# A change to a kernel

A Trainium2 kernel in raw Bass. Each change is traced through the code before it is run; then its result is given, and at the end why.

## The inputs

From the reference program:

~~~python
kernel_name = 'mk_dlrm_tower_d1_rec_r8_2c91ea'
~~~

The reference program's inputs, by name, type and shape:

~~~text
dense_ctx: float32 [1024, 16]
ids: int32 [1024, 32]
tbl_0: float32 [1250, 16]
tbl_1: float32 [125000, 16]
tbl_2: float32 [1000, 16]
tbl_3: float32 [125000, 16]
tbl_4: float32 [1000, 16]
tbl_5: float32 [12500, 16]
tbl_6: float32 [1250, 16]
tbl_7: float32 [1000, 16]
tbl_8: float32 [1000, 16]
tbl_9: float32 [125000, 16]
tbl_10: float32 [1000, 16]
tbl_11: float32 [1000, 16]
tbl_12: float32 [1250, 16]
tbl_13: float32 [125000, 16]
tbl_14: float32 [1000, 16]
tbl_15: float32 [12500, 16]
tbl_16: float32 [125000, 16]
tbl_17: float32 [1000, 16]
tbl_18: float32 [1250, 16]
tbl_19: float32 [125000, 16]
tbl_20: float32 [12500, 16]
tbl_21: float32 [1000, 16]
tbl_22: float32 [1250, 16]
tbl_23: float32 [12500, 16]
tbl_24: float32 [12500, 16]
tbl_25: float32 [125000, 16]
tbl_26: float32 [1000, 16]
tbl_27: float32 [1000, 16]
tbl_28: float32 [1000, 16]
tbl_29: float32 [1250, 16]
tbl_30: float32 [12500, 16]
tbl_31: float32 [12500, 16]
W_top1: float32 [208, 512]
b_top1: float32 [512]
W_top2: float32 [512, 256]
b_top2: float32 [256]
W_top3: float32 [256, 1]
L0_rec_W0: float32 [32, 32, 64]
L0_rec_W1: float32 [32, 64, 64]
L0_rec_W2: float32 [32, 64, 64]
~~~

## The kernel

This version passes the check below.

~~~python
import concourse.bass as bass
from concourse import mybir
from contextlib import ExitStack
COPIES = "CCCCDABDABDABDABCDABCDABCDABCD"
LIST_PARTS = ((0, 16, 0, 5, 3, 4), (0, 16, 1, 16, 4, 4), (0, 16, 0, 18, 4, 3), (0, 8, 1, 0, 1, 4), (8, 8, 1, 4, 3, 4))
LAYER0_TILES = (0, 1, 2, 3, 4)
MATES = 104
def field_of(copy):
    return 8 * "ABCD".index(COPIES[copy // 8]) + copy % 8
def cin_tower_kernel(nc, dense_t, ids, table, first_row, w_top1, b_top1, w_top2, b_top2, w_top3,
                     w0_in, w0_swapped_in, w1_in, w2_in, y_out):
    fp32, i32 = mybir.dt.float32, mybir.dt.int32
    ALU, ACT = mybir.AluOpType, mybir.ActivationFunctionType
    P = 128
    _, PERIODS, GATHERS = ids.shape
    FIELDS = len(first_row)
    EMB = table.shape[1]
    HID = w1_in.shape[2]
    CTX, BATCH = dense_t.shape
    TOP1, TOP2 = w_top1.shape[1], w_top2.shape[1]
    BT = BATCH // PERIODS
    HALF = 512
    PART = HALF // 2
    N = 2 * HALF
    DH = EMB // 2
    QUAD = P // FIELDS
    PAIR = 2
    EMBS = 2
    TILES = FIELDS // QUAD
    STEPS = 2 * TILES
    UNITS = 2
    QUADS = TILES // UNITS
    SUBS = 2 * PERIODS
    L0 = len(LAYER0_TILES)
    RING0 = 5
    GROUPS = [(0, 4), (4, 4)]
    FIRST = [(0, 2), (2, 2), (4, 1), (5, 3)]
    BUFFERS = 3
    LISTS = 3
    RING = 5
    YV, FIELD = 96, 96
    LENGTH = 8 * len(COPIES)
    LAST = PERIODS - 1
    def streams(j):
        if j == 0:
            return [(1, 0), (1, 1)]
        if j == SUBS - 1:
            return [(2, j - 1), (2, j)]
        return [(1, j + 1), (2, j - 1)]
    def slot_of(layer, s):
        return max(s - 1, 0) if layer == 1 else min(s + 1, SUBS - 1)
    def vector_units(j):
        a, b = streams(j)
        if 1 <= j < SUBS - 1:
            a, b = b, a
        if j == 1:
            return [(*stream, half, u) for half in range(2) for stream in (a, b) for u in range(UNITS)]
        if j == SUBS - 1:
            return [(*stream, half, u) for stream in (a, b) for half in range(2) for u in range(UNITS)]
        return [(*stream, half, u) for half in range(2) for u in range(UNITS) for stream in (a, b)]
    MADE = [unit for j in range(SUBS) for unit in vector_units(j)]
    def made(layer, s, half, u):
        return MADE.index((layer, s, half, u)) + 1
    def pairs_of(j, half, u):
        return 2 * UNITS * j + UNITS * half + u + 1
    def taken(layer, s, half, u):
        j = slot_of(layer, s)
        return pairs_of(j, half, u) if j < SUBS - 1 else made(layer, s, half, u) - pairs_of(j, 0, 0) + 1
    FIELDS_AT = {(0, 3): 2}
    SUM0 = {}
    for q in range(3, PERIODS):
        FIELDS_AT[2 * q - 5, 3] = q
    for q in range(2, PERIODS):
        SUM0[2 * q - 2, 0] = [(k, q) for k in range(3)]
        SUM0[2 * q - 2, 1] = [(k, q) for k in range(3, L0)]
    STRETCH = GATHERS // 4
    def stretches(q):
        if q < 2:
            return [(0, GATHERS, 0)]
        if q == 2:
            return [(0, 9, 0), (9, 4, pairs_of(0, 0, 0)), (13, 3, pairs_of(0, 0, 1))]
        if q == 3:
            return [(0, 5, pairs_of(0, 1, 0)), (5, 5, pairs_of(0, 1, 1))]
        return [(0, 5, 0), (5, 5, pairs_of(2, 1, 0)), (10, 6, pairs_of(3, 0, 0))]
    Y_FIRST = 13
    TOWER = [(0, 4), (4, 4), (8, 4), (12, 2), (14, 2)]
    TOWER_AT = {(11, 1): (0, 0), (13, 1): (0, 1), (15, 1): (0, 2), (17, 1): (0, 3),
                (19, 1): (1, 0), (21, 1): (1, 1), (23, 1): (1, 2), (25, 1): (1, 3),
                (27, 1): (2, 0), (29, 0): (2, 1), (29, 2): (2, 2), (30, 0): (2, 3),
                (30, 1): (3, 0), (31, 0): (3, 1)}
    def top1_stages(g):
        return 2 if TOWER[g][1] == 4 else 1
    def stages(g):
        return top1_stages(g) + 2
    def stages_before(g):
        return sum(stages(a) for a in range(g))
    def on_vector(q):
        return q < 2
    def made_before(q, k, vector):
        return sum(on_vector(a) == vector for a in range(q + 1) for b in range(L0) if (a, b) < (q, k))
    def slot(q, t):
        return q % BUFFERS * TILES + t
    def wait_for(eng, sem, value):
        if value > 0:
            eng.wait_ge(sem, value)
    with ExitStack() as ctx:
        def sb(name, shape, dt=fp32):
            return ctx.enter_context(nc.sbuf_tensor(name, shape, dt))
        def ps(name, shape):
            return ctx.enter_context(nc.psum_tensor(name, shape, fp32))
        def sem(name):
            return ctx.enter_context(nc.semaphore(name))
        w0 = sb("w0", [P, L0, HID])
        w1 = sb("w1", [P, STEPS, HID])
        w2 = sb("w2", [P, STEPS, HID])
        t1a = sb("t1a", [P, TOP1])
        t1b_yv = sb("t1b_yv", [P, TOP1])
        t1b, yv = t1b_yv[0:HID + CTX, :], t1b_yv[YV:YV + 1, :]
        t2 = sb("t2", [P, TOP1 // P, TOP2])
        t3 = sb("t3", [P, TOP2 // P])
        b1 = sb("b1", [P, TOP1 // P])
        b2 = sb("b2", [P, TOP2 // P])
        ident = sb("ident", [P, P])
        idx = sb("idx", [P, PERIODS, GATHERS], i32)
        emb = [sb(f"emb{n}", [P, GATHERS * EMB]) for n in range(EMBS)]
        rows = sb("rows", [P, BUFFERS * TILES, N])
        mates = sb("mates", [P, N])
        prod0 = sb("prod0", [P, RING0, N])
        prod = sb("prod", [P, RING, QUADS, HALF])
        base = prod0[:, 0, 0:GATHERS].bitcast(i32)
        zin12 = [sb(f"zin12{n}", [P, N]) for n in range(2)]
        zin3 = sb("zin3", [P, N])
        za = sb("za", [P, BATCH])
        zb_field = sb("zb_field", [P, N])
        zb, field = zb_field[0:HID + CTX, :], zb_field[FIELD:FIELD + FIELDS, :]
        zc = [sb(f"zc{n}", [P, BT]) for n in range(2)]
        h1 = sb("h1", [P, TOP1 // P, 4 * BT])
        h2 = sb("h2", [P, TOP2 // P, 4 * BT])
        w3_row, b2_row = mates[:, 0:TOP2], mates[0:1, TOP2:2 * TOP2]
        ones, y_last = mates[0:1, HALF:HALF + P], mates[:, HALF + P:HALF + P + 1]
        w0_swapped = h1[:, :, :].rearrange("p m b -> p (m b)")[:, 0:L0 * HID].rearrange("p (t k) -> p t k", k=HID)
        x1 = [ps(f"x1{n}", [P, HALF]) for n in "ab"]
        x2 = [ps(f"x2{n}", [P, HALF]) for n in "ab"]
        acc = [ps(f"acc{n}", [P, HALF]) for n in "ab"]
        acc0 = ps("acc0", [P, HALF])
        spread = ps("spread", [P, HALF])
        tower = spread
        top2_last, y_row = acc[1], x1[1][0:1, 0:P]
        field_dram = nc.dram_tensor("field_dram", [LISTS, LENGTH, N], fp32, kind="Internal").ap()
        s_w0, s_w0sum, s_w12 = sem("s_w0"), sem("s_w0sum"), sem("s_w12")
        s_top, s_ctx = sem("s_top"), sem("s_ctx")
        s_idx, s_base, s_at = sem("s_idx"), sem("s_base"), sem("s_at")
        s_ident0, s_ident = sem("s_ident0"), sem("s_ident")
        s_gather = [sem(f"s_gather{n}") for n in range(EMBS)]
        s_turned, s_field, s_listed = sem("s_turned"), sem("s_field"), sem("s_listed")
        s_mates = sem("s_mates")
        s_rows = [sem(f"s_rows{g}") for g in range(len(GROUPS))]
        s_first = [sem(f"s_first{t}") for t in range(len(FIRST))]
        s_prod0v, s_prod0p = sem("s_prod0v"), sem("s_prod0p")
        s_prod, s_used = sem("s_prod"), sem("s_used")
        s_l0 = sem("s_l0")
        s_x1 = [sem(f"s_x1{n}") for n in "ab"]
        s_x2 = [sem(f"s_x2{n}") for n in "ab"]
        s_z1, s_z2, s_z3 = sem("s_z1"), sem("s_z2"), sem("s_z3")
        s_eight, s_four, s_half12, s_half3 = sem("s_eight"), sem("s_four"), sem("s_half12"), sem("s_half3")
        s_za, s_zb, s_zc = sem("s_za"), sem("s_zb"), sem("s_zc")
        s_tower, s_act, s_y = sem("s_tower"), sem("s_act"), sem("s_y")
        s_wide, s_ones, s_z3v = sem("s_wide"), sem("s_ones"), sem("s_z3v")
        s_last1, s_last_h1, s_last2 = sem("s_last1"), sem("s_last_h1"), sem("s_last2")
        s_last3, s_last_row, s_last_y = sem("s_last3"), sem("s_last_row"), sem("s_last_y")
        def tower_cols(g):
            first, count = TOWER[g]
            return slice(first * BT, (first + count) * BT)
        def y_of(g):
            at = tower_cols(g).start % TOP1
            return yv[:, at:at + TOWER[g][1] * BT]
        def third(p):
            upper = p % 2 if p < LAST - 1 else LAST - p
            return slice(upper * HID, (upper + 1) * HID)
        def sums_alone(s):
            return acc0 if s % 2 else acc[1]
        def last_group(g):
            return g == len(TOWER) - 1
        def top1_sums(g, j):
            width = TOWER[g][1] * BT
            return (x1[0], acc[0], *x2)[j][:, 0:width] if last_group(g) else tower[:, j * width:(j + 1) * width]
        def x_of(layer, s):
            return x2 if (layer, s) == (1, 1) else x1 if layer == 1 or s == SUBS - 1 else x2
        block = ctx.enter_context(nc.Block())
        @block.sync
        def _(sp):
            def list_fields(q):
                sp.wait_ge(s_field, q + 1)
                if q >= LISTS:
                    sp.wait_ge(s_prod, made(1, 2 * (q - LISTS), 0, UNITS - 1))
                for j, count, half, first, step, times in LIST_PARTS:
                    to = bass.AP(field_dram.tensor, (q % LISTS * LENGTH + first * 8) * N,
                                 [[HALF, 2 * count], [step * 8 * N, times], [1, HALF]])
                    part = bass.AP(zb_field[:, :].tensor, (FIELD + 2 * j) * N + half * HALF,
                                   [[N, 2 * count], [0, times], [1, HALF]])
                    sp.dma_start(to, part).then_inc(s_listed, 16)
                sp.wait_ge(s_listed, (q + 1) * len(LIST_PARTS) * 16)
            def mates_in(q):
                wait_for(sp, s_prod0v, made_before(q, 0, True))
                wait_for(sp, s_prod0p, made_before(q, 0, False))
                part = bass.AP(field_dram.tensor, (q % LISTS * LENGTH + MATES) * N, [[N, P], [1, N]])
                sp.dma_start(mates[:, :], part).then_inc(s_mates, 16)
            def spread_rows(q, t, count, done):
                part = bass.AP(field_dram.tensor, (q % LISTS * LENGTH + t) * N, [[N, P], [1, count * N]])
                to = slot(q, t)
                sp.dma_start(rows[:, to:to + count, :], part).then_inc(done, 16)
            def rows_in(q, g):
                t, count = GROUPS[g]
                if q >= BUFFERS:
                    sp.wait_ge(s_prod, made(2, 2 * (q - BUFFERS) + 1, 1, g))
                wait_for(sp, s_rows[g], (q - 1) * 16)
                spread_rows(q, t, count, s_rows[g])
            def y_send(g):
                if last_group(g):
                    sp.wait_ge(s_last_y, 1)
                else:
                    sp.wait_ge(s_act, stages_before(g + 1))
                sp.dma_start(y_out[tower_cols(g), :].rearrange("b o -> o b"), y_of(g)).then_inc(s_y, 16)
            sp.dma_start(idx[:, :, :], ids).then_inc(s_idx, 16)
            sp.dma_start(w0[:, :, :], w0_in).then_inc(s_w0, 16)
            sp.dma_start(w0_swapped, w0_swapped_in).then_inc(s_w0, 16)
            for w, w_in in ((w1, w1_in), (w2, w2_in)):
                sp.dma_start(w[:, :, :], w_in).then_inc(s_w12, 16)
            sp.dma_start(t1a[:, :], w_top1[0:P, :]).then_inc(s_top, 16)
            sp.dma_start(t1b[:, :], w_top1[P:, :]).then_inc(s_top, 16)
            sp.dma_start(t2[:, :, :], w_top2.rearrange("(t p) n -> p t n", p=P)).then_inc(s_top, 16)
            sp.dma_start(t3[:, :], w_top3.rearrange("(t p) o -> p (t o)", p=P),
                         allow_slow_non_contiguous=True).then_inc(s_top, 16)
            sp.dma_start(b1[:, :], b_top1.rearrange("(t p) -> p t", p=P),
                         allow_slow_non_contiguous=True).then_inc(s_top, 16)
            sp.dma_start(b2[:, :], b_top2.rearrange("(t p) -> p t", p=P),
                         allow_slow_non_contiguous=True).then_inc(s_top, 16)
            sp.dma_start(zb[HID:HID + CTX, :], dense_t).then_inc(s_ctx, 16)
            list_fields(0)
            mates_in(0)
            for g, (t, count) in enumerate(FIRST):
                spread_rows(0, t, count, s_first[g])
            for q in range(1, PERIODS):
                list_fields(q)
                mates_in(q)
                for g in range(len(GROUPS)):
                    rows_in(q, g)
                if q == Y_FIRST:
                    y_send(0)
                    sp.wait_ge(s_y, 16)
            sp.wait_ge(s_prod0p, (PERIODS - 2) * L0)
            sp.dma_start(w3_row, bass.AP(w_top3.tensor, w_top3.offset, [[0, P], [1, TOP2]])).then_inc(s_wide, 16)
            sp.dma_start(b2_row, b_top2.rearrange("(o n) -> o n", o=1)).then_inc(s_wide, 16)
            y_send(1)
            sp.wait_ge(s_y, 32)
            for g in range(2, len(TOWER)):
                y_send(g)
            sp.wait_ge(s_y, len(TOWER) * 16)
        @block.gpsimd
        def _(pool):
            nc.gpsimd.memset(ident[:, :], 0.0).then_inc(s_ident0, 1)
            pool.wait_ge(s_ident0, 1)
            nc.gpsimd.affine_select(out=ident[:, :], in_=ident[:, :], compare_op=ALU.not_equal, fill=1.0,
                                    base=0, pattern=[[-1, P]], channel_multiplier=1).then_inc(s_ident, 1)
            def gather(q, first, count):
                if q >= PERIODS:
                    return
                if first == 0:
                    wait_for(pool, s_turned, q - EMBS + 1)
                for j in range(first, first + count):
                    pool.indirect_dma_start(
                        out=emb[q % EMBS][:, j * EMB:(j + 1) * EMB], out_offset=None, in_=table,
                        in_offset=bass.IndirectOffsetOnAxis(ap=idx[:, q, j:j + 1], axis=0)
                    ).then_inc(s_gather[q % EMBS], 16)
            def gather_early(q):
                for first, count, pairs in stretches(q):
                    wait_for(pool, s_used, pairs)
                    gather(q, first, count)
            def product0(q, k):
                t = LAYER0_TILES[k]
                if k == 0:
                    pool.wait_ge(s_mates, (q + 1) * 16)
                for g, (start, _) in enumerate(GROUPS):
                    if t == start:
                        pool.wait_ge(s_rows[g], q * 16)
                wait_for(pool, s_l0, q * L0 + k - RING0 + 1)
                nc.gpsimd.tensor_tensor(prod0[:, (q * L0 + k) % RING0, :], rows[:, slot(q, t), :], mates[:, :],
                                        ALU.mult).then_inc(s_prod0p, 1)
            def add_halves(z, n, done):
                by_d = z.rearrange("k (b d) -> k b d", d=EMB)
                nc.gpsimd.tensor_tensor(by_d[:, :, 0:DH], by_d[:, :, 0:DH], by_d[:, :, DH:EMB], ALU.add).then_inc(s_eight, 1)
                pool.wait_ge(s_eight, n)
                nc.gpsimd.tensor_tensor(by_d[:, :, 0:QUAD], by_d[:, :, 0:QUAD], by_d[:, :, QUAD:DH], ALU.add).then_inc(s_four, 1)
                pool.wait_ge(s_four, n)
                nc.gpsimd.tensor_tensor(by_d[:, :, 0:PAIR], by_d[:, :, 0:PAIR], by_d[:, :, PAIR:QUAD], ALU.add).then_inc(done, 1)
            def halve12(p):
                pool.wait_ge(s_z1, p + 1)
                pool.wait_ge(s_z2, 2 * p + 2)
                add_halves(zin12[p % 2][:, :], p + p // 2 + 1, s_half12)
            def halve3(p):
                pool.wait_ge(s_z3, 2 * p + 2)
                if p == LAST - 1:
                    pool.wait_ge(s_half12, PERIODS)
                    add_halves(zin3[third(p), :], PERIODS + p // 2 + 1, s_half3)
                else:
                    add_halves(zin3[:, :], p + p // 2 + 2, s_half3)
            pool.wait_ge(s_at, 1)
            gather_early(0)
            pool.wait_ge(s_turned, 1)
            gather_early(1)
            pool.wait_ge(s_l0, L0)
            gather_early(2)
            gather_early(3)
            halve12(0)
            gather(3, 10, 2)
            gather(3, 3 * STRETCH, STRETCH)
            for k in range(L0):
                product0(2, k)
            gather_early(4)
            for q in range(3, PERIODS):
                for k in range(3):
                    product0(q, k)
                gather(q + 2, 0, STRETCH)
                for k in range(3, L0):
                    product0(q, k)
                gather(q + 2, STRETCH, STRETCH)
                halve12(q - 2)
                gather(q + 2, 2 * STRETCH, STRETCH)
                if q % 2 == 1:
                    halve3(q - 2)
                gather(q + 2, 3 * STRETCH, STRETCH)
            halve12(LAST - 1)
            pool.wait_ge(s_prod0p, (PERIODS - 2) * L0)
            nc.gpsimd.memset(ones, 1.0).then_inc(s_ones, 1)
            halve12(LAST)
            halve3(LAST - 1)
        @block.vector
        def _(dve):
            for f, row in enumerate(first_row):
                part = slice(f // GATHERS * BT, (f // GATHERS + 1) * BT)
                last = nc.vector.memset(base[part, f % GATHERS:f % GATHERS + 1], row)
            last.then_inc(s_base, 1)
            dve.wait_ge(s_base, 1)
            dve.wait_ge(s_idx, 16)
            base_row = base.rearrange("q (o j) -> q o j", o=1).to_broadcast([P, PERIODS, GATHERS])
            nc.vector.tensor_tensor(idx[:, :, :], idx[:, :, :], base_row, ALU.add).then_inc(s_at, 1)
            dve.wait_ge(s_w0, 32)
            nc.vector.tensor_tensor(w0[:, :, :], w0[:, :, :], w0_swapped, ALU.add).then_inc(s_w0sum, 1)
            def rows_wait(q, t):
                if q == 0:
                    for g, (start, _) in enumerate(FIRST):
                        if t == start:
                            dve.wait_ge(s_first[g], 16)
                else:
                    for g, (start, _) in enumerate(GROUPS):
                        if t == start:
                            dve.wait_ge(s_rows[g], q * 16)
            def product0(q, k):
                t = LAYER0_TILES[k]
                if k == 0:
                    dve.wait_ge(s_mates, (q + 1) * 16)
                rows_wait(q, t)
                wait_for(dve, s_l0, q * L0 + k - RING0 + 1)
                nc.vector.tensor_tensor(prod0[:, (q * L0 + k) % RING0, :], rows[:, slot(q, t), :], mates[:, :],
                                        ALU.mult).then_inc(s_prod0v, 1)
            def outer(layer, s, half, u):
                n = made(layer, s, half, u) - 1
                q, c = s // 2, s % 2
                if (layer, half, c) == (1, 0, 0):
                    for t in range(QUADS * u, QUADS * (u + 1)):
                        rows_wait(q, t)
                if u == 0:
                    dve.wait_ge((s_x1 if layer == 1 else s_x2)[half], s + 1)
                if n >= RING:
                    dve.wait_ge(s_used, taken(*MADE[n - RING]))
                at = slot(q, QUADS * u)
                parts = 2 if n == len(MADE) - 1 else 1
                count = QUADS // parts
                xs = x_of(layer, s)[half][:, :].rearrange("q (o n) -> q o n", o=1).to_broadcast([P, count, HALF])
                for t in range(0, QUADS, count):
                    nc.vector.tensor_tensor(prod[:, n % RING, t:t + count, :],
                                            rows[:, at + t:at + t + count, c * HALF:(c + 1) * HALF], xs,
                                            ALU.mult).then_inc(s_prod, 1)
            def sum_d(to, z, count, done):
                nc.vector.tensor_reduce(to[:, :], z[:, :].rearrange("k (b d) -> k b d", d=EMB)[:, :, 0:count],
                                        mybir.AxisListType.X, ALU.add).then_inc(done, 1)
            def sum12(p):
                dve.wait_ge(s_half12, p + 1)
                sum_d(za[:, p * BT:(p + 1) * BT], zin12[p % 2], PAIR, s_za)
            def sum3(p):
                if p < LAST:
                    dve.wait_ge(s_half3, (p + 1) // 2 if p < LAST - 1 else PERIODS // 2)
                if p < LAST - 1:
                    wait_for(dve, s_zb, p - 3)
                    sum_d(zc[p // 2 % 2], zin3, PAIR, s_zc)
                elif p == LAST - 1:
                    wait_for(dve, s_zb, p - 2)
                    sum_d(zc[p // 2 % 2][third(p), :], zin3[third(p), :], PAIR, s_zc)
                else:
                    s, by_d = 2 * p + 1, zin3[third(p), :].rearrange("k (b d) -> k d b", d=EMB)
                    dve.wait_ge(s_used, taken(2, s, 1, UNITS - 1))
                    nc.vector.tensor_scalar_max(by_d[:, DH:DH + DH // 2, :],
                                                sums_alone(s)[0:HID, 0:PART].rearrange("k (d b) -> k d b", b=BT),
                                                0.0).then_inc(s_z3v, 1)
                    dve.wait_ge(s_z3, 2 * p + 2)
                    dve.wait_ge(s_z3v, 1)
                    sum_d(zb[0:HID, p * BT:(p + 1) * BT], zin3[third(p), :], EMB, s_zb)
            for k in range(L0):
                product0(0, k)
            for j in range(SUBS):
                for i, unit in enumerate(vector_units(j)):
                    outer(*unit)
                    if j % 2 == 1:
                        if i == 2 and j > 1:
                            sum12(j // 2 - 1)
                        if i == 5 and j == SUBS - 1:
                            sum12(LAST)
                        if i == 6 and j > 1 and (j % 4 == 1 or j == SUBS - 1):
                            sum3(j // 2 - 1)
                if j == 0:
                    for k in range(L0):
                        product0(1, k)
            sum3(LAST)
            dve.wait_ge(s_wide, 32)
            dve.wait_ge(s_last2, 1)
            nc.vector.scalar_tensor_tensor(w3_row, top2_last[:, 0:TOP2], 0.0, w3_row, ALU.max, ALU.mult,
                                           accum_out=y_last).then_inc(s_last3, 1)
        @block.tensor
        def _(pe):
            def turn_fields(q, towers):
                wait_for(pe, s_field, q)
                wait_for(pe, s_act, towers)
                pe.wait_ge(s_gather[q % EMBS], (q // EMBS + 1) * GATHERS * 16)
                by_d = emb[q % EMBS][:, :].rearrange("b (n d) -> b d n", d=DH)
                for d in range(DH):
                    part = slice(d % QUAD * FIELDS, (d % QUAD + 1) * FIELDS)
                    mm = nc.tensor.matmul(spread[part, d // QUAD * P:(d // QUAD + 1) * P], by_d[:, d, :], ident[:, :],
                                          start=True, stop=True)
                mm.then_inc(s_turned, 1)
            def contract(to, w, operand, first, last):
                for c in range(2):
                    mm = nc.tensor.matmul(to[c * HID:(c + 1) * HID, :], w, operand[:, c * HALF:(c + 1) * HALF],
                                          start=first, stop=last)
                return mm
            def keep_busy(to, times):
                for _ in range(times):
                    nc.tensor.matmul(to, w1[:, 0:2, :].rearrange("p s k -> p (s k)"),
                                     w2[:, 0:TILES, :].rearrange("p s k -> p (s k)"), start=True, stop=True)
            def layer0(k, q):
                if on_vector(q):
                    pe.wait_ge(s_prod0v, made_before(q, k, True) + 1)
                else:
                    pe.wait_ge(s_prod0p, made_before(q, k, False) + 1)
                if k == 0:
                    wait_for(pe, s_x1[1], 2 * q)
                    wait_for(pe, s_z1, q)
                contract(acc0, w0[:, k, :], prod0[:, (q * L0 + k) % RING0, :], k == 0, k == L0 - 1).then_inc(s_l0, 1)
            def outer(j, half, u):
                units = [(*stream, half, u) for stream in streams(j)]
                pe.wait_ge(s_prod, max(made(*unit) for unit in units))
                if (half, u) == (0, 0) and j >= 2:
                    pe.wait_ge(s_x2[1], j)
                for i in range(QUADS):
                    step = half * TILES + QUADS * u + i
                    for side, (layer, s, _, _) in enumerate(units):
                        mm = nc.tensor.matmul(acc[j % 2][side * HID:(side + 1) * HID, :],
                                              (w1 if layer == 1 else w2)[:, step, :],
                                              prod[:, (made(layer, s, half, u) - 1) % RING, i, :],
                                              start=(step == 0), stop=(step == STEPS - 1))
                mm.then_inc(s_used, 1)
            def outer_alone(s, half, u):
                n = made(2, s, half, u) - 1
                pe.wait_ge(s_prod, n + 1)
                if (half, u) == (0, 0):
                    if s % 2 == 0:
                        pe.wait_ge(s_x2[1], SUBS - 1)
                    else:
                        pe.wait_ge(s_z1, PERIODS)
                for i in range(QUADS):
                    step = half * TILES + QUADS * u + i
                    if n == len(MADE) - 1 and i == QUADS // 2:
                        pe.wait_ge(s_prod, n + 2)
                    for c in range(2):
                        mm = nc.tensor.matmul(sums_alone(s)[c * HID:(c + 1) * HID, 0:PART],
                                              w2[:, step, :], prod[:, n % RING, i, c * PART:(c + 1) * PART],
                                              start=(step == 0), stop=(step == STEPS - 1))
                mm.then_inc(s_used, 1)
            def tower_step(g, stage, fields):
                first, count = TOWER[g]
                width = count * BT
                cols = tower_cols(g)
                parts = TOP1 // P // top1_stages(g)
                wait_for(pe, s_act, stages_before(g) + stage)
                pe.wait_ge(s_field, fields)
                if stage < top1_stages(g):
                    m = [slice((parts * stage + j) * P, (parts * stage + j + 1) * P) for j in range(parts)]
                    pe.wait_ge(s_za, first + count)
                    pe.wait_ge(s_zb, first + count)
                    for j in range(parts):
                        nc.tensor.matmul(top1_sums(g, j), t1a[:, m[j]], za[:, cols], start=True, stop=False)
                        mm = nc.tensor.matmul(top1_sums(g, j), t1b[:, m[j]], zb[:, cols], start=False, stop=True)
                elif stage == top1_stages(g):
                    for j in range(TOP2 // P):
                        for k in range(TOP1 // P):
                            mm = nc.tensor.matmul(tower[:, j * width:(j + 1) * width], t2[:, k, j * P:(j + 1) * P],
                                                  h1[:, k, 0:width], start=(k == 0), stop=(k == TOP1 // P - 1))
                else:
                    for k in range(TOP2 // P):
                        mm = nc.tensor.matmul(tower[0:1, 0:width], t3[:, k:k + 1], h2[:, k, 0:width],
                                              start=(k == 0), stop=(k == TOP2 // P - 1))
                mm.then_inc(s_tower, 1)
            def last_tower(g, fields):
                first, count = TOWER[g]
                cols = tower_cols(g)
                m = [slice(j * P, (j + 1) * P) for j in range(TOP1 // P)]
                pe.wait_ge(s_za, first + count)
                pe.wait_ge(s_z2, SUBS)
                pe.wait_ge(s_z3, SUBS - 2)
                for j in range(TOP1 // P):
                    nc.tensor.matmul(top1_sums(g, j), t1a[:, m[j]], za[:, cols], start=True, stop=False)
                pe.wait_ge(s_z3, SUBS - 1)
                pe.wait_ge(s_wide, 32)
                pe.wait_ge(s_ones, 1)
                nc.tensor.matmul(top2_last[:, 0:TOP2], ones, b2_row, start=True, stop=False)
                pe.wait_ge(s_zb, first + count)
                for j in range(TOP1 // P):
                    nc.tensor.matmul(top1_sums(g, j), t1b[:, m[j]], zb[:, cols], start=False,
                                     stop=True).then_inc(s_last1, 1)
                for k in range(TOP1 // P):
                    pe.wait_ge(s_last_h1, k + 1)
                    mm = nc.tensor.matmul(top2_last[:, 0:TOP2], h1[:, k, 0:count * BT], t2[:, k, :], start=False,
                                          stop=(k == TOP1 // P - 1))
                mm.then_inc(s_last2, 1)
                tower_step(g - 1, 2, fields)
                pe.wait_ge(s_last3, 1)
                nc.tensor.matmul(y_row, y_last, ident[:, :], start=True, stop=True).then_inc(s_last_row, 1)
            pe.wait_ge(s_ident, 1)
            turn_fields(0, 0)
            pe.wait_ge(s_w12, 32)
            pe.wait_ge(s_listed, len(LIST_PARTS) * 16)
            keep_busy(acc[1][:, :], 5)
            pe.wait_ge(s_w0sum, 1)
            for k in range(L0):
                layer0(k, 0)
            turn_fields(1, 0)
            keep_busy(acc[1][:, :], 5)
            pe.wait_ge(s_top, 6 * 16)
            pe.wait_ge(s_ctx, 16)
            towers, turned = 0, 2
            for j in range(SUBS):
                for i in range(2 * UNITS if j < SUBS - 1 else 4 * UNITS):
                    if j < SUBS - 1:
                        outer(j, i // UNITS, i % UNITS)
                    else:
                        outer_alone(*vector_units(j)[i][1:])
                    if (j, i) == (0, 2 * UNITS - 1):
                        for k in range(L0):
                            layer0(k, 1)
                    if (j, i) in TOWER_AT:
                        g, stage = TOWER_AT[j, i]
                        tower_step(g, stage, turned)
                        towers += 1
                    if (j, i) in FIELDS_AT:
                        turn_fields(FIELDS_AT[j, i], towers)
                        turned += 1
                    if (j, i) == (0, 2 * UNITS - 1):
                        keep_busy(acc[1][:, :], 5)
                    if (j, i) == (1, UNITS - 1):
                        pe.wait_ge(s_field, turned)
                        keep_busy(spread[:, :], 3)
                    for k, q in SUM0.get((j, i), []):
                        layer0(k, q)
            last_tower(len(TOWER) - 1, turned)
        @block.scalar
        def _(act):
            def fields_out(q):
                act.wait_ge(s_turned, q + 1)
                wait_for(act, s_listed, q * len(LIST_PARTS) * 16)
                by_d = field[:, :].rearrange("n (f g d b) -> n d g f b", f=2, g=DH // QUAD, b=BT)
                turned = spread[:, 0:2 * P].rearrange("q (g f b) -> q g f b", f=2, b=BT)
                for d in range(QUAD):
                    last = nc.scalar.activation(by_d[:, d, :, :, :], turned[d * FIELDS:(d + 1) * FIELDS, :, :, :], ACT.Copy)
                last.then_inc(s_field, 1)
            def relu_twice(to, src, done):
                for h in range(2):
                    last = nc.scalar.activation(to[h * HID:(h + 1) * HID, :], src, ACT.Relu)
                last.then_inc(done, 1)
            def relu_changed_over(to, src, done):
                for block in range(P // FIELDS):
                    of = (block + 1) % 2 * FIELDS
                    last = nc.scalar.activation(to[block * FIELDS:(block + 1) * FIELDS, :], src[of:of + FIELDS, :],
                                                ACT.Relu)
                last.then_inc(done, 1)
            def relu_by_d(to, src, c, count):
                by_d = to.rearrange("k (b d) -> k d b", d=EMB)
                return nc.scalar.activation(by_d[:, c * count:(c + 1) * count, :], src.rearrange("k (d b) -> k d b", b=BT),
                                            ACT.Relu)
            def layer0_of(s):
                return acc0[s % 2 * HID:(s % 2 + 1) * HID, :]
            def stream_of(layer, s):
                j = slot_of(layer, s)
                side = streams(j).index((layer, s))
                return acc[j % 2][side * HID:(side + 1) * HID, :]
            def input1(s, half):
                if s >= 2:
                    act.wait_ge(s_prod, made(1, 0 if s == 2 else s - 1, half, UNITS - 1))
                if half == 0:
                    act.wait_ge(s_l0, (s // 2 + 1) * L0)
                    relu_twice(x_of(1, s)[0], layer0_of(s), s_x1[0])
                else:
                    relu_changed_over(x_of(1, s)[1], layer0_of(s), s_x1[1])
            def input2(s, half):
                act.wait_ge(s_used, taken(1, s, 1, UNITS - 1))
                last = (1, 1) if s == 0 else (1, s) if s == SUBS - 1 else (2, s - 1)
                act.wait_ge(s_prod, made(*last, half, UNITS - 1))
                if half == 0:
                    relu_twice(x_of(2, s)[0], stream_of(1, s), s_x2[0])
                else:
                    relu_changed_over(x_of(2, s)[1], stream_of(1, s), s_x2[1])
            def z1(q):
                if q >= 2:
                    act.wait_ge(s_za, q - 1)
                for c in range(2):
                    last = relu_by_d(zin12[q % 2][0:HID, :], layer0_of(2 * q + c), c, DH)
                last.then_inc(s_z1, 1)
            def z2(s):
                act.wait_ge(s_used, taken(1, s, 1, UNITS - 1))
                relu_by_d(zin12[s // 2 % 2][HID:P, :], stream_of(1, s), s % 2, DH).then_inc(s_z2, 1)
            def z3(s):
                act.wait_ge(s_used, taken(2, s, 1, UNITS - 1))
                wait_for(act, s_zc, s // 4)
                if slot_of(2, s) < SUBS - 1:
                    last = relu_by_d(zin3[third(s // 2), :], stream_of(2, s), s % 2, DH)
                else:
                    for c in range(2) if s < SUBS - 1 else (1,):
                        last = relu_by_d(zin3[third(s // 2), :], sums_alone(s)[c * HID:(c + 1) * HID, 0:PART], s % 2 * 2 + c, DH // 2)
                last.then_inc(s_z3, 1)
            def zb_out(periods):
                act.wait_ge(s_zc, periods[-1] // 2 + 1)
                for p in periods:
                    nc.scalar.activation(zb[0:HID, p * BT:(p + 1) * BT], zc[p // 2 % 2][third(p), :],
                                         ACT.Copy).then_inc(s_zb, 1)
            def tower_step(g, stage):
                width = TOWER[g][1] * BT
                parts = TOP1 // P // top1_stages(g)
                act.wait_ge(s_tower, stages_before(g) + stage + 1)
                if stage == stages(g) - 1 and g >= 2:
                    act.wait_ge(s_y, 16 if g == 2 else 32)
                if stage < top1_stages(g):
                    for j in range(parts):
                        m = parts * stage + j
                        done = nc.scalar.activation(h1[:, m, 0:width], top1_sums(g, j), ACT.Relu,
                                                    bias=b1[:, m:m + 1])
                elif stage == top1_stages(g):
                    for j in range(TOP2 // P):
                        done = nc.scalar.activation(h2[:, j, 0:width], tower[:, j * width:(j + 1) * width], ACT.Relu,
                                                    bias=b2[:, j:j + 1])
                else:
                    done = nc.scalar.activation(y_of(g), tower[0:1, 0:width], ACT.Copy)
                done.then_inc(s_act, 1)
            fields_out(0)
            input1(0, 0)
            input1(1, 0)
            fields_out(1)
            input1(0, 1)
            input1(1, 1)
            z1(0)
            act.wait_ge(s_top, 6 * 16)
            input2(0, 0)
            input2(0, 1)
            input1(2, 0)
            fields_out(2)
            input1(2, 1)
            z1(1)
            z2(0)
            z2(1)
            for j in range(1, SUBS):
                if j >= 2:
                    input2(j - 1, 1)
                    if j < SUBS - 1:
                        input1(j + 1, 1)
                    if j == SUBS - 1:
                        input2(j, 0)
                        input2(j, 1)
                    z2(j)
                    z3(j - 2)
                    if j % 4 == 2 and j > 2:
                        zb_out([j // 2 - 3, j // 2 - 2])
                    if (j - 1, 3) in FIELDS_AT:
                        fields_out(FIELDS_AT[j - 1, 3])
                    if j % 2 == 1 and j < SUBS - 1:
                        z1(j // 2 + 1)
                if j < SUBS - 1:
                    input2(j, 0)
                if j < SUBS - 2:
                    input1(j + 2, 0)
                for i in range(4 * UNITS):
                    if (j, i) in TOWER_AT:
                        tower_step(*TOWER_AT[j, i])
            z3(SUBS - 2)
            zb_out([LAST - 1])
            z3(SUBS - 1)
            for j in range(TOP1 // P):
                act.wait_ge(s_last1, j + 1)
                nc.scalar.activation(h1[:, j, 0:TOWER[-1][1] * BT], top1_sums(len(TOWER) - 1, j), ACT.Relu,
                                     bias=b1[:, j:j + 1]).then_inc(s_last_h1, 1)
            tower_step(len(TOWER) - 2, 2)
            act.wait_ge(s_last_row, 1)
            nc.scalar.activation(y_of(len(TOWER) - 1), y_row, ACT.Copy).then_inc(s_last_y, 1)
def kernel(**inputs):
    import numpy as np
    import concourse.bacc as bacc
    from concourse.bass_utils import run_bass_kernel_spmd
    nc = bacc.Bacc("TRN2", target_bir_lowering=False, num_devices=1)
    given = dict(inputs)
    given["dense_t"] = np.asarray(given.pop("dense_ctx")).T
    fields = np.asarray(given["ids"]).shape[1]
    tables = [np.asarray(given.pop(f"tbl_{f}")) for f in range(fields)]
    given["table"] = np.concatenate(tables)
    first_row = [sum(len(t) for t in tables[:f]) for f in range(fields)]
    given["ids"] = np.asarray(given["ids"]).reshape(16, 64, 2, 16).transpose(2, 1, 0, 3).reshape(128, 16, 16)
    p, s = np.arange(128)[:, None], np.arange(16)[None, :]
    m = np.array([[field_of(a + t) for t in range(8)] for a in range(128)])
    h = p % 32 + 32 * ((p // 32 + s // 8) % 2)
    for name in ("L0_rec_W1", "L0_rec_W2"):
        given[name] = np.asarray(given[name])[np.tile(m, 2), h]
    w0 = np.asarray(given.pop("L0_rec_W0"))
    given["w0"], given["w0_swapped"] = np.zeros((2, 128, len(LAYER0_TILES), w0.shape[2]), w0.dtype)
    seen = set()
    for k, tile in enumerate(LAYER0_TILES):
        for q in range(128):
            a, b = field_of(q + MATES), m[q, tile]
            if (a, b) not in seen:
                given["w0"][q, k] = w0[a, b]
                if a != b:
                    given["w0_swapped"][q, k] = w0[b, a]
                seen |= {(a, b), (b, a)}
    assert len(seen) == w0.shape[0] * w0.shape[1]
    arrays, aps = {}, {}
    for name, value in given.items():
        a = np.ascontiguousarray(value)
        arrays[f"in_{name}"] = a
        aps[name] = nc.dram_tensor(f"in_{name}", a.shape, mybir.dt.from_np(a.dtype), kind="ExternalInput").ap()
    batch = inputs["ids"].shape[0]
    y = nc.dram_tensor("out_y", (batch, 1), mybir.dt.float32, kind="ExternalOutput").ap()
    cin_tower_kernel(nc, aps["dense_t"], aps["ids"], aps["table"], first_row,
                     aps["W_top1"], aps["b_top1"], aps["W_top2"], aps["b_top2"], aps["W_top3"],
                     aps["w0"], aps["w0_swapped"], aps["L0_rec_W1"], aps["L0_rec_W2"], y)
    return run_bass_kernel_spmd(nc, [arrays], core_ids=[0]).results[0]["out_y"]
~~~

## The check

Each version is built for the chip and then run in the instruction-level simulator with its race detector on. The run must end, and the outputs must be finite and agree with the reference within bounds. A version can fail by a data race, a semaphore race, a deadlock, NaN or inf, wrong values, a read of memory that it has not written, or a refusal by the build. The simulator fills memory that was never written with NaN and refuses most reads of bytes that still belong to an earlier tile.

## Change 1, to the kernel above

~~~diff
--- before.py
+++ after.py
@@ -162,7 +162,7 @@
         s_x1 = [sem(f"s_x1{n}") for n in "ab"]
         s_x2 = [sem(f"s_x2{n}") for n in "ab"]
         s_z1, s_z2, s_z3 = sem("s_z1"), sem("s_z2"), sem("s_z3")
-        s_eight, s_four, s_half12, s_half3 = sem("s_eight"), sem("s_four"), sem("s_half12"), sem("s_half3")
+        s_eight, s_four, s_pair = sem("s_eight"), sem("s_four"), sem("s_pair")
         s_za, s_zb, s_zc = sem("s_za"), sem("s_zb"), sem("s_zc")
         s_tower, s_act, s_y = sem("s_tower"), sem("s_act"), sem("s_y")
         s_wide, s_ones, s_z3v = sem("s_wide"), sem("s_ones"), sem("s_z3v")
@@ -286,24 +286,28 @@
                 wait_for(pool, s_l0, q * L0 + k - RING0 + 1)
                 nc.gpsimd.tensor_tensor(prod0[:, (q * L0 + k) % RING0, :], rows[:, slot(q, t), :], mates[:, :],
                                         ALU.mult).then_inc(s_prod0p, 1)
-            def add_halves(z, n, done):
+            def add_halves(to, z, n, done):
                 by_d = z.rearrange("k (b d) -> k b d", d=EMB)
                 nc.gpsimd.tensor_tensor(by_d[:, :, 0:DH], by_d[:, :, 0:DH], by_d[:, :, DH:EMB], ALU.add).then_inc(s_eight, 1)
                 pool.wait_ge(s_eight, n)
                 nc.gpsimd.tensor_tensor(by_d[:, :, 0:QUAD], by_d[:, :, 0:QUAD], by_d[:, :, QUAD:DH], ALU.add).then_inc(s_four, 1)
                 pool.wait_ge(s_four, n)
-                nc.gpsimd.tensor_tensor(by_d[:, :, 0:PAIR], by_d[:, :, 0:PAIR], by_d[:, :, PAIR:QUAD], ALU.add).then_inc(done, 1)
+                nc.gpsimd.tensor_tensor(by_d[:, :, 0:PAIR], by_d[:, :, 0:PAIR], by_d[:, :, PAIR:QUAD], ALU.add).then_inc(s_pair, 1)
+                pool.wait_ge(s_pair, n)
+                nc.gpsimd.tensor_tensor(to, by_d[:, :, 0], by_d[:, :, 1], ALU.add).then_inc(done, 1)
             def halve12(p):
                 pool.wait_ge(s_z1, p + 1)
                 pool.wait_ge(s_z2, 2 * p + 2)
-                add_halves(zin12[p % 2][:, :], p + p // 2 + 1, s_half12)
+                add_halves(za[:, p * BT:(p + 1) * BT], zin12[p % 2][:, :], p + p // 2 + 1, s_za)
             def halve3(p):
                 pool.wait_ge(s_z3, 2 * p + 2)
                 if p == LAST - 1:
-                    pool.wait_ge(s_half12, PERIODS)
-                    add_halves(zin3[third(p), :], PERIODS + p // 2 + 1, s_half3)
-                else:
-                    add_halves(zin3[:, :], p + p // 2 + 2, s_half3)
+                    pool.wait_ge(s_za, PERIODS)
+                    wait_for(pool, s_zb, p - 2)
+                    add_halves(zc[p // 2 % 2][third(p), :], zin3[third(p), :], PERIODS + p // 2 + 1, s_zc)
+                else:
+                    wait_for(pool, s_zb, p - 3)
+                    add_halves(zc[p // 2 % 2][:, :], zin3[:, :], p + p // 2 + 2, s_zc)
             pool.wait_ge(s_at, 1)
             gather_early(0)
             pool.wait_ge(s_turned, 1)
@@ -381,46 +385,26 @@
                     nc.vector.tensor_tensor(prod[:, n % RING, t:t + count, :],
                                             rows[:, at + t:at + t + count, c * HALF:(c + 1) * HALF], xs,
                                             ALU.mult).then_inc(s_prod, 1)
-            def sum_d(to, z, count, done):
-                nc.vector.tensor_reduce(to[:, :], z[:, :].rearrange("k (b d) -> k b d", d=EMB)[:, :, 0:count],
-                                        mybir.AxisListType.X, ALU.add).then_inc(done, 1)
-            def sum12(p):
-                dve.wait_ge(s_half12, p + 1)
-                sum_d(za[:, p * BT:(p + 1) * BT], zin12[p % 2], PAIR, s_za)
-            def sum3(p):
-                if p < LAST:
-                    dve.wait_ge(s_half3, (p + 1) // 2 if p < LAST - 1 else PERIODS // 2)
-                if p < LAST - 1:
-                    wait_for(dve, s_zb, p - 3)
-                    sum_d(zc[p // 2 % 2], zin3, PAIR, s_zc)
-                elif p == LAST - 1:
-                    wait_for(dve, s_zb, p - 2)
-                    sum_d(zc[p // 2 % 2][third(p), :], zin3[third(p), :], PAIR, s_zc)
-                else:
-                    s, by_d = 2 * p + 1, zin3[third(p), :].rearrange("k (b d) -> k d b", d=EMB)
-                    dve.wait_ge(s_used, taken(2, s, 1, UNITS - 1))
-                    nc.vector.tensor_scalar_max(by_d[:, DH:DH + DH // 2, :],
-                                                sums_alone(s)[0:HID, 0:PART].rearrange("k (d b) -> k d b", b=BT),
-                                                0.0).then_inc(s_z3v, 1)
-                    dve.wait_ge(s_z3, 2 * p + 2)
-                    dve.wait_ge(s_z3v, 1)
-                    sum_d(zb[0:HID, p * BT:(p + 1) * BT], zin3[third(p), :], EMB, s_zb)
+            def last_sum3(p):
+                s, by_d = 2 * p + 1, zin3[third(p), :].rearrange("k (b d) -> k d b", d=EMB)
+                dve.wait_ge(s_used, taken(2, s, 1, UNITS - 1))
+                nc.vector.tensor_scalar_max(by_d[:, DH:DH + DH // 2, :],
+                                            sums_alone(s)[0:HID, 0:PART].rearrange("k (d b) -> k d b", b=BT),
+                                            0.0).then_inc(s_z3v, 1)
+                dve.wait_ge(s_z3, 2 * p + 2)
+                dve.wait_ge(s_z3v, 1)
+                nc.vector.tensor_reduce(zb[0:HID, p * BT:(p + 1) * BT],
+                                        zin3[third(p), :].rearrange("k (b d) -> k b d", d=EMB),
+                                        mybir.AxisListType.X, ALU.add).then_inc(s_zb, 1)
             for k in range(L0):
                 product0(0, k)
             for j in range(SUBS):
-                for i, unit in enumerate(vector_units(j)):
+                for unit in vector_units(j):
                     outer(*unit)
-                    if j % 2 == 1:
-                        if i == 2 and j > 1:
-                            sum12(j // 2 - 1)
-                        if i == 5 and j == SUBS - 1:
-                            sum12(LAST)
-                        if i == 6 and j > 1 and (j % 4 == 1 or j == SUBS - 1):
-                            sum3(j // 2 - 1)
                 if j == 0:
                     for k in range(L0):
                         product0(1, k)
-            sum3(LAST)
+            last_sum3(LAST)
             dve.wait_ge(s_wide, 32)
             dve.wait_ge(s_last2, 1)
             nc.vector.scalar_tensor_tensor(w3_row, top2_last[:, 0:TOP2], 0.0, w3_row, ALU.max, ALU.mult,
~~~

### Trace

**Step 1. The hunks in order.**
- Semaphores: `s_half12` and `s_half3` go and `s_pair` comes, one fewer in all.
- `add_halves` gains a parameter `to` and a fourth `tensor_tensor` on GpSimd. It adds `by_d[:, :, 0]` and `by_d[:, :, 1]` into `to`. The third add now increments `s_pair`, and a wait on `s_pair` follows it.
- `halve12` now writes `za` and increments `s_za`.
- `halve3` now writes `zc`, increments `s_zc`, and waits on `s_zb`. For p = 14 it waits on `s_za` where it waited on `s_half12`.
- Vector: `sum_d`, `sum12` and `sum3` go for p < 15, along with their waits on `s_half12`, `s_half3` and `s_zb`. `last_sum3` keeps the p = 15 branch. The loop loses its `i` tests.

**Step 2. Names and operands.** No remaining line uses `s_half12`, `s_half3`, `sum12` or `sum3`. `PAIR` and `QUAD` remain defined. With BATCH 1024, PERIODS 16 and EMB 16, BT is 64 and N is 1024. `by_d` is [128, 64, 16], and each integer index gives [128, 64] with a step of 16 elements. `za[:, p*64:(p+1)*64]` and `zc[n][:, :]` are both [128, 64]. For p = 14, `third(14)` has upper = 15 - 14 = 1, so source and target are both partitions 64 to 127, shape [64, 64]. All are fp32 in SBUF, with no PSUM operand on GpSimd. The operands are legal.

**Step 3. Does `n` match the count of `s_pair`?** Each call adds one to `s_eight`, `s_four` and `s_pair`.
- `halve12(0)`: 1. `halve12(1)`: 2. `halve3(1)`: 1+0+2 = 3. `halve12(2)`: 4. `halve12(3)`: 5. `halve3(3)`: 6.
- `halve12(13)`: 13+6+1 = 20. `halve3(13)`: 21. `halve12(14)`: 22. `halve12(15)`: 23. `halve3(14)`: 16+7+1 = 24.

That is the call order. The Trainium skill's GPSIMD reference warns that consecutive Pool instructions are no barrier between cores. Here `pool.wait_ge(s_pair, n)` stands between the third add and the fourth, so the dependent read has its completion wait.

**Step 4. Can `zin12` be overwritten while the fourth add reads it?** `z1(q)` has `act.wait_ge(s_za, q - 1)` for q ≥ 2. For q = 2 that is 1, which the fourth add of `halve12(0)` gives on completion. For q = 15 it is 14, from `halve12(13)`, the same buffer 1. `z2(4)` writes the lower half at j = 4, after `z1(2)` at j = 3 on the same queue had waited. For q = 0 and 1 the buffers are fresh. The increment moved along with the last reader, so the reuse is ordered.

**Step 5. `zc` reuse.** The removed vector waits were `s_zb` ≥ p-3 and ≥ p-2, and both now appear in `halve3`. p = 1 and 3 fill buffers 0 and 1 first. p = 5 refills buffer 0 and waits for 2, meaning periods 0 and 1 were copied out. p = 13 (buffer 0) waits for 10, past p = 9. p = 14 (buffer 1) waits for 12, past p = 11. On the reading side `zb_out` waits `periods[-1] // 2 + 1`: 1 for [0,1], 7 for [12,13], 8 for [14]. Those are the counts that seven odd halves and then p = 14 give.

**Step 6. `zin3` reuse by ScalarE.** `z3(s)` waits `s_zc` ≥ s//4. s = 4 needs 1, which is `halve3(1)`. s = 28, 29 and 30 need 7, which is `halve3(13)`, the last full-width use. s = 30 and 31 touch partitions 0-63, disjoint from `halve3(14)` on 64-127. These hold.

**Step 7. `zin3` against VectorE.** `last_sum3(15)` writes `zin3[0:64]`, d 8 to 11. The last earlier reader used to be VectorE's own `sum3(13)`. Now the earlier reader and writer is GpSimd in `halve3(13)`. Is there a path? Vector's units (2, 31, …) wait `s_x2[half]` ≥ 32, which `input2(31, …)` increments at ACT's j = 31. ACT ran `z3(28)` at j = 30 before that, with `act.wait_ge(s_zc, 7)`. The seventh `s_zc` increment is the final add of `halve3(13)`, which follows its three waited adds. So the vector write comes after all of them. ACT's own writes are d 0-7 and 12-15, and the final reduce waits `s_z3` ≥ 32 and `s_z3v` ≥ 1.

**Step 8. Did PE lean on `s_za` for vector order?** `s_za` reaching 16 used to imply that vector units through i = 5 of j = 31 were done. `last_tower` then writes `x1[0]`, `acc[0]`, `x2[0]` and `x2[1]`. Vector reads `x1` and `x2` in its last units. PE's `outer_alone` calls come first, and the last waits `s_prod` at n+1 and n+2, so every product is complete and every x read done. The ACT reads of `acc[0]` are covered by `s_z2` ≥ 32 and `s_z3` ≥ 30. `top2_last` in `acc[1]` follows `s_z3` ≥ 31. `last_sum3` reads `acc0`, which the last tower does not use. No bank collision arises.

**Step 9. Towers 0 to 3.** They wait `s_za` ≥ first + count before reading `za`, and the increment is attached to the writing add. `tower` is `spread`, which VectorE never reads, so no lost vector order matters there. `h1` aliases `w0_swapped`, last read by the vector add that increments `s_w0sum`. PE waits on that long before the first tower.

**Step 10. Semaphore producers.** `s_za` and `s_zc` have GpSimd alone, and each increment is followed by waited work. `s_zb` has ACT for 15 and vector for the last one. Vector's one needs `s_z3` ≥ 32, issued after `zb_out([14])`. Pool's highest wait is 12, so no foreign increment can meet it.

**Step 11. Can the new waits lock?** `halve3(p)` already waits for `z3(2p+1)`, run at ACT's j = 2p+3. `s_zb` ≥ p-3 comes from `zb_out` at j = 2p-4, earlier on that queue: for p = 5, j = 6 against 13. For p = 14, 12 comes at j = 26. `pool.wait_ge(s_za, 16)` follows `halve12(15)` on the same queue. The first tower at (11, 1) needs `s_za` ≥ 4 from `halve12(3)`, in pool's q = 5. That needs `z2(7)` at ACT's j = 7 and `s_l0` ≥ 25, given at PE's (6, 1). No cycle appears, and `s_za` no longer passes through VectorE.

**Step 12. Values.** A reduce over two elements and one add give the same sum. All 128 rows of `za` and the needed rows of `zc` are written.

**Step 13. Weighing.** No fault was found. The riskiest access is the vector write into `zin3[0:64]` after GpSimd took over the reads. It is closed by `wait_for(act, s_zc, s // 4)` in `z3(28)`, followed by `input2(31, …)` and the wait on `s_x2`. A small doubt stays with how the race detector follows that long path. The forecast is a pass.

Verdict before the run: it passes the check (chance of passing: 94 in 100).

### Result

The version passed the check. It also gave the right result on a Trainium2 chip.

## Why change 1 passed

A near version failed with a data race:

~~~text
RaceCondition: Serialization hazard (Pool instruction with Q7 core 4 reading SBUF partitions 64-79 then Pool instruction with Q7 core 0 reading SBUF partitions 64-79): the earlier instruction is Pool instruction #426 and engine Pool is only synchronized with Pool instructions through #425 when the current instruction issues; two Q7 cores both reading, or both writing, the same 16 SBUF partitions at the same time can corrupt data and hang the Pool engine (seen on trn2 hardware). Make the Pool engine wait for the earlier instruction's completion before it issues the current one.
Earlier instruction:
[cut]
~~~

From that version to this one:

~~~diff
--- before.py
+++ after.py
@@ -303,4 +303,5 @@
                 pool.wait_ge(s_z3, 2 * p + 2)
                 if p == LAST - 1:
+                    pool.wait_ge(s_za, PERIODS)
                     wait_for(pool, s_zb, p - 2)
                     add_halves(zc[p // 2 % 2][third(p), :], zin3[third(p), :], PERIODS + p // 2 + 1, s_zc)
~~~

The fragile place is the hand-over at the end of the Pool stream, from `halve12(LAST)` to `halve3(LAST - 1)`. The first works on `zin12[p % 2][:, :]`, starting at partition 0, so core 4 serves 64-79. The second works on `zin3[third(p), :]`. There `third(14)` is partitions 64 to 127, and cores are counted from that start, so core 0 serves 64-79. Different buffers do not help: the hazard is two cores on the same 16 partitions.

`pool.wait_ge(s_za, PERIODS)` keeps it right. `halve12` runs 16 times, and the fourth add now carries the `s_za` increment, so the count 16 means the last one has finished. The waits on `s_eight`, `s_four` and `s_pair` cover only the first three adds.

The near version lacks just that line. Its message has core 4, then core 0, on 64-79, with Pool synchronized only through #425. Instruction #426 is likely the fourth add of `halve12(LAST)`, and the current one likely the first add of `halve3(LAST - 1)`. The remaining waits there, on `s_z3` and `s_zb`, do not cover that add.

Before the change, `pool.wait_ge(s_half12, PERIODS)` did this job. The deciding rule comes from the message. The Trainium skill's GPSIMD reference supports its basis: consecutive Pool instructions are no barrier between cores.

The trace in hindsight. The pass was forecast without closing the real risk. Steps 3 to 8 soundly close the dependent read and the buffer reuse, but none asks which core serves partitions 64-127 when an operand starts at 64. Step 11 cites `pool.wait_ge(s_za, 16)` only to rule out a deadlock, and step 13 calls the vector write into `zin3[0:64]` the riskiest access.

Step 10 is false in "each increment is followed by waited work": the eighth `s_zc` increment, from `halve3(LAST - 1)`, is the last Pool instruction. The recounts of steps 3, 5, 6 and 11 hold: 24 calls, `s_zb` 12, `s_zc` 7, `s_l0` 25. The result settles step 13's doubt about the detector following the long path.

To carry over. When a change moves or adds the last increment of a Pool sequence, check each neighbouring pair of Pool instructions whose operands start at different partitions.
